# A change to a kernel

A Trainium2 kernel in raw Bass. Each change is traced through the code before it is run; then its result is given, and at the end why.

## The inputs

From the reference program:

~~~python
kernel_name = 'mk_prb_d1_jaxref_r4_38b7f1'
~~~

The reference program's inputs, by name, type and shape:

~~~text
L0_attn_x: float32 [2, 2048, 256]
L0_attn_time_decay: float32 [256]
L0_attn_time_first: float32 [256]
L0_attn_key_w: float32 [256, 256]
L0_attn_value_w: float32 [256, 256]
L0_attn_recep_w: float32 [256, 256]
L0_attn_out_w: float32 [256, 256]
L0_ffn_gate_w: float32 [8, 256]
L0_ffn_gate_b: float32 [8]
L0_ffn_w1: float32 [8, 256, 256]
L0_ffn_b1: float32 [8, 256]
L0_ffn_w3: float32 [8, 256, 256]
L0_ffn_b3: float32 [8, 256]
L0_ffn_w2: float32 [8, 256, 256]
L0_ffn_b2: float32 [8, 256]
L0_ffn_ws1: float32 [512, 256]
L0_ffn_bs1: float32 [512]
L0_ffn_ws3: float32 [512, 256]
L0_ffn_bs3: float32 [512]
L0_ffn_ws2: float32 [256, 512]
L0_ffn_bs2: float32 [256]
~~~

## The kernel

This version passes the check below. Parts that the changes do not touch are left out, as marked.

~~~python
from contextlib import ExitStack
import concourse.bass as bass
from concourse import mybir
F32 = mybir.dt.float32
F32R = mybir.dt.float32r
BF16 = mybir.dt.bfloat16
F16 = mybir.dt.float16
I32 = mybir.dt.int32
ALU = mybir.AluOpType
ACT = mybir.ActivationFunctionType
AX_X = mybir.AxisListType.X
ds = bass.ds
P = 128
B, T, C = 2, 2048, 256
TOK = B * T
E, TOPK = 8, 2
FF, SF = 256, 512
KC = C // P
KS = SF // P
TIMES = 256
STEP = B * TIMES
NSTEP = T // TIMES
Q = STEP // P
NT = TOK // P
HALF = TIMES // P
WALL = 2 * FF + C
# ... lines 27 to 33 stand in the diff
BATCH = 8
class At:
    def __init__(self, u, r, n):
        self.u, self.r, self.n = u, r, n
    def plus(self, d):
        q, r = divmod(self.r + d, self.n)
        return At(self.u + q if q else self.u, r, self.n)
    @property
    def i(self):
        return self.u * self.n + self.r
    def uses(self, bufs):
        assert self.n % bufs == 0
        return self.u * (self.n // bufs) + self.r // bufs
    def buf(self, bufs):
        return self.r % bufs
def at_least(eng, sem, value):
    if isinstance(value, int) and value <= 0:
        return
    eng.wait_ge(sem, value)
class Own:
    def __init__(self, eng, sem):
        self.eng, self.sem, self.n = eng, sem, 0
    def mark(self, ins):
        ins.then_inc(self.sem, 1)
        self.n += 1
    def wait(self):
        self.eng.wait_ge(self.sem, self.n)
    def link(self, ins):
        self.mark(ins)
        self.wait()
class OwnIn:
    def __init__(self, eng, sem, at, per, done=0):
        self.eng, self.sem, self.base, self.per, self.n = eng, sem, at.i * per + done, per, 0
    def mark(self, ins):
        ins.then_inc(self.sem, 1)
        self.n += 1
    def wait(self):
        self.eng.wait_ge(self.sem, self.base + self.n)
    def link(self, ins):
        self.mark(ins)
        self.wait()
    def close(self):
        assert self.n == self.per, (self.n, self.per)
def build(nc, x, decay, first, wvr, wo, gate_w, gate_b, w_all, w_first, b_all, ws13, bs1, bs3, ws2, out):
    xn_d = nc.dram_tensor("xn_rows", (TOK, C), F32, kind="Internal").ap()
    xT_d = nc.dram_tensor("xn_columns", (P, NSTEP, KC * STEP), F32, kind="Internal").ap()
    tab_d = nc.dram_tensor("mix_tables", (T // PIECE, P, 3, KC, PIECE), F32, kind="Internal").ap()
    nw_d = nc.dram_tensor("first_rows", (2 * E, 2 * FF), F32, kind="Internal").ap()
    y_d = nc.dram_tensor("expert_rows", (TILES * P, C), F32, kind="Internal").ap()
    with ExitStack() as kept:
# ... lines 84 to 90 stand in the diff
        vec_tf = sb("vec_tf", [P, KC], F32)
        vec_td = sb("vec_td", [P, KC], F32)
        y_stored = [kept.enter_context(nc.semaphore(f"y_stored{b}")) for b in range(2)]
        coef_stored = kept.enter_context(nc.semaphore("coef_stored"))
        with ExitStack() as experts:
            y = [sb(f"y{b}", [P, 2, C], F32, experts, "right") for b in range(2)]
# ... lines 97 to 109 stand in the diff
            vr_hi, vr_lo = (sb(f"vr_{s}", [P, KC, 2 * C], F32R) for s in ("hi", "lo"))
            col_hi0 = sb("col_hi0", [P, KC, STEP], F32R)
# ... lines 112 to 134 stand in the diff
                route_sync(sp)
                experts_sync(sp)
# ... lines 137 to 152 left out
            @block.vector
            def _(dve):
# ... lines 155 to 162 stand in the diff
        def bank(name, shape):
            return ctx.enter_context(nc.psum_tensor(name, shape, F32))
        def sem(name):
            return kept.enter_context(nc.semaphore(name))
        NN = 4
        MADE, BOTH, HIGH, LOW = 4, 6, 13, 2
        xT = [sb(f"xT{b}", [P, KC, STEP], F32) for b in range(NSTEP)]
        xin = [t[:].rearrange("p k n -> p (k n)").rearrange("p (q c) -> p q c", q=Q) for t in xT]
        late = sb("map0", [P, NT * E], F32)
# ... lines 172 to 178 stand in the diff
        w_parts = [w[:].rearrange("p e k n -> p (e k) n") for w in (w_hi, w_lo)]
        maps = [late] + [sb(f"map{n}", [P, NT * E], F32) for n in range(1, 4)]
        stats = [sb(f"stats{b}", [P, Q, 6], F32) for b in range(2)]
        mv = [sb(f"mv{b}", [P, Q, 2], F32) for b in range(2)]
# ... lines 183 to 188 left out
        GROUPS = [(0, 5), (5, NSTEP)]
# ... lines 190 to 199 left out
        before = sb("before", [P, P], BF16)
# ... lines 201 to 204 left out
        score = maps[0][:].rearrange("p (j e) -> p j e", e=E)
        work = maps[1][:].rearrange("p (j e) -> p j e", e=E)
        left = maps[3][:].rearrange("p (j e) -> p j e", e=E)
        work2 = maps[2][:].rearrange("p (j e) -> p j e", e=E)
        hots = sb("hots", [P, TOPK, NT, E], F32)
# ... lines 210 to 215 stand in the diff
        ntile_i = sb("ntile_i", [P, E + 1], I32)
        bounds = sb("bounds", [P, E + 1], F32)
        last_b = sb("last_b", [P, E], F16)
        tile_no = sb("tile_no", [P, TILES, E], F16)
        exp_f = sb("exp_f", [P, TILES], F32)
# ... lines 221 to 239 left out
        ps_w = [ps_G[0][:], ps_G[1][:]] + [ps_L[b][:].rearrange("p q n -> p (q n)") for b in range(2)]
# ... lines 241 to 249 left out
        s_both = sem("s_both")
# ... lines 251 to 257 left out
        s_wlo = sem("s_wlo")
# ... lines 259 to 268 left out
        s_Lg = sem("s_Lg")
        s_LT = sem("s_LT")
# ... lines 271 to 277 stand in the diff
        s_second = sem("s_second")
        s_gate = sem("s_gate")
# ... lines 280 to 284 left out
        s_tok = sem("s_tok")
# ... lines 286 to 352 left out
        def gpsimd(pool):
# ... lines 354 to 362 left out
            nc.gpsimd.affine_select(out=ident[:], in_=ident[:], compare_op=ALU.not_equal, fill=1.0,
                                    base=0, pattern=[[-1, P]], channel_multiplier=1).then_inc(s_const, 1)
            nc.gpsimd.affine_select(out=before_f[:], in_=ones_f[:], compare_op=ALU.is_ge, fill=0.0,
                                    base=0, pattern=[[-1, P]], channel_multiplier=1).then_inc(s_const, 1)
            nc.gpsimd.iota(lane_i[:], pattern=[[1, P]], base=0, channel_multiplier=0).then_inc(s_const, 1)
            nc.gpsimd.iota(tok_i[:].rearrange("p (i b h) -> p i b h", b=B, h=HALF),
                           pattern=[[TIMES, NSTEP], [T, B], [P, HALF]], base=-TOK // 2,
                           channel_multiplier=1).then_inc(s_const, 1)
            nc.gpsimd.iota(row_i[:], pattern=[[0, 1]], base=0, channel_multiplier=1).then_inc(s_const, 1)
            nc.gpsimd.iota(desc_i[:], pattern=[[-1, E]], base=E, channel_multiplier=0).then_inc(s_const, 1)
# ... lines 373 to 381 stand in the diff
            pool.dma_start(nw_d, w_neg[0:2 * E, :]).then_inc(s_negd, 16)
            pool.wait_ge(s_negd, 16)
# ... lines 384 to 386 left out
        def scalar(act):
            def root(a):
                act.wait_ge(s_var, a.i + 1)
                nc.scalar.activation(std[a.buf(2)][:], mv[a.buf(2)][:, :, 1], ACT.Sqrt, bias=eps[:]).then_inc(s_std, 1)
            def logit(g):
                act.wait_ge(s_L, g + 1)
                at_least(act, s_LT, g - 1)
                nc.scalar.activation(gated[g % 2][:], ps_G[g % 2][:], ACT.Identity, bias=gb[:]).then_inc(s_Lg, 1)
# ... lines 395 to 435 left out
            for i in range(2, NSTEP):
# ... lines 437 to 444 left out
                if i == 6:
                    act.wait_ge(s_neg, 1)
                    nc.scalar.activation(first_r[:], w_neg[:], ACT.Copy).then_inc(s_firsts, 1)
# ... lines 448 to 451 left out
            nc.scalar.activation(score[:], work[:], ACT.Exp).then_inc(s_exp, 1)
            act.wait_ge(s_second, 2)
            nc.scalar.activation(gates[:, 1, :], behind[:], ACT.Exp).then_inc(s_gate, 1)
# ... lines 455 to 457 left out
                made_lo(act, i)
                split(MADE + i)
# ... lines 460 to 469 stand in the diff
            def turn(a):
                pe.wait_ge(s_xn, a.i + 1)
                pe.wait_ge(s_xna, a.i + 1)
                at_least(pe, s_xT, a.i - 1)
                for k in range(KC):
                    for q in range(Q):
                        mm = nc.tensor.transpose(ps_T[a.buf(2)][k][:, q * P:(q + 1) * P],
                                                 xn[a.buf(NN)][:, q, k * P:(k + 1) * P], ident[:])
                mm.then_inc(s_T, 1)
# ... lines 479 to 546 left out
        def vector(dve):
# ... lines 548 to 614 left out
            def choose(n, first_step, last_step):
                t = slice(first_step * Q, last_step * Q)
                count = (last_step - first_step) * Q
                def wide(ap):
                    return ap[:, :, None].broadcast_to([P, count, E])
                dve.wait_ge(s_Lc, n + 1)
                own.link(nc.vector.tensor_reduce(red[:, t], logits[:, t], AX_X, ALU.max))
                ins = nc.vector.tensor_tensor(work[:, t], logits[:, t], wide(red[:, t]), ALU.subtract)
                ins.then_inc(s_shift, 1)
                dve.wait_ge(s_shift, n + 1)
# ... lines 625 to 632 stand in the diff
                dve.wait_ge(s_second, n + 1)
# ... lines 634 to 648 stand in the diff
                                    ALU.subtract).then_inc(s_firsts, 1)
            choose(0, 0, EARLY)
            take(len(GROUPS) - 1)
            choose(1, EARLY, NSTEP)
            own.link(nc.vector.tensor_tensor(mask[:], hot[0].rearrange("p j e -> p e j"),
                                             hot[1].rearrange("p j e -> p e j"), ALU.add))
            nc.vector.tensor_tensor_scan(out=upto[:].rearrange("p e j -> p (e j)"),
                                         data0=keep[:].rearrange("p e j -> p (e j)"),
                                         data1=mask[:].rearrange("p e j -> p (e j)"), initial=0.0,
                                         op0=ALU.mult, op1=ALU.add).then_inc(s_upto, 1)
# ... lines 659 to 680 left out
            for n in range(PAIRS // BATCH):
# ... lines 682 to 689 left out
                nc.vector.tensor_tensor(hot_in[n % 2][:], part_b[:, 1, sl][:, None, :].broadcast_to([P, P, BATCH]),
                                        lane_b[:], ALU.is_equal).then_inc(s_hot, 1)
                dve.wait_ge(s_hott, n + 1)
                tj = n * BATCH % NT
                nc.vector.tensor_tensor(hot_tok[n % 2], hot_tile[n % 2][:],
                                        tok_b[:, tj:tj + BATCH][:, None, :].broadcast_to([P, TILES, BATCH]),
                                        ALU.mult).then_inc(s_hotd, 1)
            dve.wait_ge(s_hotmm, PAIRS // BATCH)
            own.link(nc.vector.tensor_scalar(tok_f[:], ps_tok, float(TOK // 2), None, ALU.add))
            nc.vector.tensor_scalar(tile_tok[:], tok_f[:], 0.0, float(TOK - 1), ALU.max, ALU.min
                                    ).then_inc(s_tok, 1)
            own.link(nc.vector.tensor_tensor(
# ... lines 702 to 722 stand in the diff
        def bank(name, shape):
# ... lines 724 to 735 stand in the diff
        x_lo = [sb(f"x_lo{b}", [P, 2, KC, P], F32R) for b in range(2)]
# ... lines 737 to 747 left out
        decay = sb("decay_t", [P, KC, PIECE], F32)
# ... lines 749 to 754 left out
        ps_y = [bank(f"ps_y{b}", [P, 2, C]) for b in range(2)]
# ... lines 756 to 765 left out
        c_hlo = sem("c_hlo")
# ... lines 767 to 783 stand in the diff
        c_wlo = sem("c_wlo")
# ... lines 785 to 803 left out
        def sync(sp):
# ... lines 805 to 818 left out
            sp.wait_ge(s_tok, 1)
            for a in range(DUOS + 1):
# ... lines 821 to 829 left out
                if a == A_LOADS:
# ... lines 831 to 840 stand in the diff
                if a == 4 * LAST_V + 4:
                    assert (LAST_V - 1) % 2 == 0
                    sp.wait_ge(coef_stored, LAST_V * 16)
                    sp.dma_start(col0[:].rearrange("p k n -> p (k n)"), columns).then_inc(c_col, 16)
            sp.wait_ge(t_est, NPIECE * 16)
            sp.wait_ge(c_ld, len(loads) * 16)
        def gpsimd(pool):
            def gather(a):
                b, n = a % NG, tiles(a)
                at_least(pool, c_tx, a - NG + 1)
                for t in range(n):
                    pool.sem_inc(c_go, 1)
                    pool.indirect_dma_start(
                        out=xg[b][:, t, :], out_offset=None, in_=xn_d[:, :],
                        in_offset=bass.IndirectOffsetOnAxis(ap=tile_tok[:, first_tile(a) + t:first_tile(a) + t + 1], axis=0)
                    ).then_inc(c_gath[b], 16)
            def denominator(v):
# ... lines 858 to 865 left out
                nc.gpsimd.tensor_scalar(den[:], den[:], 1e-6, 2.0, ALU.add, ALU.mult).then_inc(t_den, 1)
            def factors(v):
                f = firsts[v % 2]
# ... lines 869 to 882 stand in the diff
                nc.gpsimd.tensor_tensor(lo[:], raw[:], hi[:].bitcast(F32), ALU.subtract).then_inc(c_wlo, 1)
            pool.wait_ge(s_tok, 1)
            for stored in s_xout:
                pool.wait_ge(stored, NSTEP // len(s_xout) * 32)
            AHEAD = NG + 2
            for a in range(AHEAD):
                gather(a)
            for a in range(DUOS):
# ... lines 891 to 902 stand in the diff
                    factors(v - 1)
                if r == 3 and v < NPIECE:
                    denominator(v)
        def tensor(pe):
            def experts(a):
# ... lines 908 to 925 left out
            def up(a, es):
# ... lines 927 to 930 left out
                for t in range(tiles(a)):
                    mm = three(ps_g[a % 2][:, t, :], x_hi[a % 2][:, t], x_lo[a % 2][:, t], es[t],
                               slice(0, 2 * FF), True)
                mm.then_inc(c_g, 1)
            def turn_h(a):
                pe.wait_ge(c_h, a + 1)
                at_least(pe, c_hlo, a)
                for t in range(tiles(a)):
                    for k in range(KC):
                        mm = nc.tensor.transpose(ps_h[:, t, k, :], hid[:, t, k * P:(k + 1) * P], ident[:])
# ... lines 941 to 948 stand in the diff
                               slice(2 * FF, WALL), True)
                mm.then_inc(c_y, 1)
            es = {}
# ... lines 952 to 963 stand in the diff
            es[1] = experts(1)
# ... lines 965 to 977 left out
        def scalar(act):
# ... lines 979 to 1003 left out
            def halves(v):
# ... lines 1005 to 1011 left out
                nc.scalar.activation(decay[:], dif[:, 1], ACT.Relu).then_inc(t_sides, 1)
            def exps(v):
                f = firsts[v % 2]
                act.wait_ge(t_sides, v + 1)
                nc.scalar.activation(decay[:], decay[:], ACT.Exp, scale=-1.0).then_inc(t_exp, 1)
                if v == 0:
                    act.wait_ge(t_feed, 2)
                for c in range(KC):
                    nc.scalar.activation(f[:, 0, c, :], f[:, 0, c, :], ACT.Exp, scale=-1.0, bias=feed[:, c:c + 1])
# ... lines 1021 to 1030 stand in the diff
                split_hi(act, i)
            cut_x(2)
            for a in range(DUOS):
# ... lines 1034 to 1041 left out
                    exps(v)
                if a > 0:
# ... lines 1044 to 1053 stand in the diff
                if a == DUOS - 2:
                    act.wait_ge(c_col, 16)
                    nc.scalar.activation(col[1][:], col0[:], ACT.Copy).then_inc(c_whi, 1)
            result(DUOS - 1)
        def vector(dve):
# ... lines 1059 to 1101 left out
            def scan_b(v):
# ... lines 1103 to 1107 left out
                for c in range(KC):
                    ins = nc.vector.tensor_tensor_scan(out=s_b[:, c, 1:PIECE + 1], data0=decay[:, c, :],
                                                       data1=one[:].broadcast_to([P, PIECE]), initial=s_b[:, c, 0:1],
                                                       op0=ALU.mult, op1=ALU.add)
                ins.then_inc(t_bb, 1)
            def invert(v, i):
                c, h = divmod(i, 2)
                part = den[:, c, h * (PIECE // 2):(h + 1) * (PIECE // 2)]
                dve.wait_ge(t_den, v + 1)
# ... lines 1117 to 1132 stand in the diff
            nc.vector.memset(s_p[:, :, 0:1], -10000.0)
            nc.vector.tensor_scalar(grow[:], vec_td[:], 0.0, None, ALU.max).then_inc(t_own, 1)
            dve.wait_ge(t_own, 1)
            nc.vector.tensor_scalar(feed[:], vec_td[:], -10000.0, None, ALU.add).then_inc(t_feed, 1)
            dve.wait_ge(t_feed, 1)
            nc.vector.tensor_scalar(feed[:], feed[:], 10000.0, 0.0, ALU.add, ALU.min).then_inc(t_feed, 1)
# ... lines 1139 to 1147 left out
            for a in range(DUOS):
# ... lines 1149 to 1177 left out
                if r == 2:
                    if 0 < v < NPIECE:
                        scan_b(v)
                    if 0 < v < NPIECE:
# ... lines 1182 to 1192 stand in the diff
        def bank(name, shape):
            return ctx.enter_context(nc.psum_tensor(name, shape, F32))
        def sem(name):
            return kept.enter_context(nc.semaphore(name))
        s13_hi, s13_lo = (sb(f"s13_{s}", [P, KC, 2 * SF], F32R) for s in ("hi", "lo"))
# ... lines 1198 to 1211 stand in the diff
        th = sb("th", [P, KC, B, TIMES], F32)
        rw = sb("rw", [P, KC, B, TIMES], F32)
        a_hi = sb("a_hi", [P, KC, STEP], F32R)
        a_lo = sb("a_lo", [P, KC, STEP], F32R)
# ... lines 1216 to 1221 left out
        ps_w = [bank(f"ps_w{b}", [P, STEP]) for b in range(4)]
        b_xT = [sem(f"b_xT{b}") for b in range(2)]
        b_res = [sem(f"b_res{b}") for b in range(2)]
        b_ost = [sem(f"b_ost{b}") for b in range(2)]
        b_gath = [sem(f"b_gath{b}") for b in range(2)]
        b_zero = sem("b_zero")
        b_idx = sem("b_idx")
        b_go = sem("b_go")
        b_whi = sem("b_whi")
# ... lines 1231 to 1237 stand in the diff
        b_rw = sem("b_rw")
        b_ahi = sem("b_ahi")
# ... lines 1240 to 1245 left out
        b_slo = sem("b_slo")
        b_o = sem("b_o")
# ... lines 1248 to 1254 stand in the diff
        LAST = At(NSTEP // 2 - 1, 1, 2)
        def steps(eng, body):
# ... lines 1257 to 1263 left out
        def sync(sp):
# ... lines 1265 to 1288 left out
            def step(a, first, left):
# ... lines 1290 to 1294 left out
                for b in range(B):
                    sp.wait_ge(b_fin, a.i * Q + (b + 1) * HALF)
                    sp.dma_start(ov[ds(a.i, 1), :, b, :, :].rearrange("o p h c -> p (o h) c"),
                                 res[a.buf(2)][:, b * HALF:(b + 1) * HALF, :]).then_inc(b_ost[a.buf(2)], 16)
                if left > 1:
                    load_rows(a.plus(2))
            steps(sp, step)
            for b in range(2):
                sp.wait_ge(b_ost[b], NSTEP // 2 * 32)
# ... lines 1304 to 1310 stand in the diff
                    for q in range(Q):
                        pool.indirect_dma_start(
# ... lines 1313 to 1330 stand in the diff
                nc.tensor.matmul(out, w_hi, x_hi, start=start, stop=False)
                nc.tensor.matmul(out, w_hi, x_lo, start=False, stop=False)
                return nc.tensor.matmul(out, w_lo, x_hi, start=False, stop=stop)
            def columns(out, hi, lo, n0, xh, xl):
                for k in range(KC):
                    mm = three(out, hi[:, k, n0:n0 + P], lo[:, k, n0:n0 + P], xh[:, k, :], xl[:, k, :],
                               k == 0, k == KC - 1)
                return mm
            def values(a):
# ... lines 1340 to 1345 left out
                for m in range(KC):
                    mm = columns(ps_r[:, m, :], vr_hi, vr_lo, C + m * P, x_hi[a.buf(2)], x_lo[a.buf(2)])
                mm.then_inc(b_r, 1)
            def shared(a):
                for m in range(KS):
# ... lines 1351 to 1354 left out
                    columns(ps_w[m % 2 * 2][:], s13_hi, s13_lo, m * P, x_hi[a.buf(2)], x_lo[a.buf(2)])
                    columns(ps_w[m % 2 * 2 + 1][:], s13_hi, s13_lo, SF + m * P, x_hi[a.buf(2)],
# ... lines 1357 to 1371 stand in the diff
                    pe.wait_ge(b_h, a.i * KS + KS - 1)
                    for q in range(early):
# ... lines 1374 to 1391 left out
            def step(a, first, left):
                values(a)
                if first:
                    pe.wait_ge(e_yc, DUOS)
                    pe.wait_ge(b_wlo, 1)
                else:
                    outputs(a.plus(-1))
                shared(a)
# ... lines 1400 to 1406 stand in the diff
            def cut_x(a):
                act.wait_ge(b_xT[a.buf(2)], (a.uses(2) + a.buf(2)) * 16)
                at_least(act, b_z, a.i * KS - KS)
                nc.scalar.activation(x_hi[a.buf(2)][:], xT[a.buf(2)][:], ACT.Copy).then_inc(b_xhi, 1)
# ... lines 1411 to 1451 left out
        def vector(dve):
            def wide(ap):
                return ap[:, :, None, :].broadcast_to([P, KC, B, TIMES])
# ... lines 1455 to 1479 left out
            def receive(a):
                dve.wait_ge(b_tanh, a.i + 1)
                at_least(dve, b_ahi, a.i)
                nc.vector.scalar_tensor_tensor(
                    out=rw[:].rearrange("p k b t -> p (k b t)"), in0=th[:].rearrange("p k b t -> p (k b t)"),
                    scalar=1.0, in1=part_a[:].rearrange("p k b t -> p (k b t)"), op0=ALU.add, op1=ALU.mult
                ).then_inc(b_rw, 1)
# ... lines 1487 to 1494 stand in the diff
                    ins = nc.vector.scalar_tensor_tensor(
                        out=res[buf][:, q, :], in0=yg[buf][:, k, q, :],
                        scalar=gates[:, k, ds(a.i * Q + q, 1)], in1=res[buf][:, q, :],
                        op0=ALU.mult, op1=ALU.add)
                if g % 2:
                    ins.then_inc(b_slot, 1)
            def add_outputs(a, q0=0, q1=Q):
                dve.wait_ge(b_slot, a.i * TOPK + TOPK)
                for q in range(q0, q1):
                    dve.wait_ge(b_o, a.i * Q + q + 1)
# ... lines 1505 to 1526 left out
            def step(a, first, left):
# ... lines 1528 to 1545 left out
                for m in range(KS):
# ... lines 1547 to 1551 left out
                    if m == (1 if left > 0 else KS - 1) and not first:
                        experts(a, 3)
                if first:
                    for g in range(TOPK * 2):
                        experts(a, g)
            dve.wait_ge(e_y, DUOS)
            nc.vector.memset(sa[:, :, 0:1], 0.0).then_inc(b_zero, 1)
            dve.wait_ge(b_zero, 1)
            for n, (raw, hi, lo) in enumerate(splits):
                dve.wait_ge(b_whi, n + 1)
                nc.vector.tensor_tensor(lo[:], raw[:], hi[:].bitcast(F32), ALU.subtract).then_inc(b_wlo, 1)
# ... lines 1563 to 1566 left out
def kernel(**inputs):
# ... lines 1568 to 1570 left out
    def get(name):
        return np.asarray(inputs[name])
# ... lines 1573 to 1578 left out
    bias = np.concatenate([get("L0_ffn_b1"), get("L0_ffn_b3")], axis=1)
    arrays = {
        "x": get("L0_attn_x"),
        "decay": by_partition(get("L0_attn_time_decay")),
        "first": by_partition(get("L0_attn_time_first")),
        "wvr": np.concatenate([cols("L0_attn_value_w"), cols("L0_attn_recep_w")], axis=1),
        "wo": cols("L0_attn_out_w"),
        "gate_w": by_partition(cols("L0_ffn_gate_w")),
# ... lines 1587 to 1593 stand in the diff
        "ws2": cols("L0_ffn_ws2"),
    }
    arrays = {k: np.ascontiguousarray(v) for k, v in arrays.items()}
# ... lines 1597 to 1603 left out
~~~

## The check

Each version is built for the chip and then run in the instruction-level simulator with its race detector on. The run must end, and the outputs must be finite and agree with the reference within bounds. A version can fail by a data race, a semaphore race, a deadlock, NaN or inf, wrong values, a read of memory that it has not written, or a refusal by the build. The simulator fills memory that was never written with NaN and refuses most reads of bytes that still belong to an earlier tile.

## Change 1, to the kernel above

~~~diff
--- before.py
+++ after.py
@@ -27,7 +27,6 @@
 TILES = TOK * TOPK // P + E - 1
 DUOS = -(-TILES // 2)
 EPS = 1e-5
-TERMS = 32
 PIECE = 256
 NPIECE = T // PIECE
 PAIRS = TOPK * NT
@@ -84,7 +83,9 @@
         def sb(name, shape, dt, stack=kept, side=None):
             return stack.enter_context(nc.sbuf_tensor(name, shape, dt, side=side))
         ident = sb("ident", [P, P], F32)
-        slots = sb("slots", [P, TOPK, NT], I32)
+        picks = sb("picks", [P, 2 * TOPK, NT], I32)
+        slots, bias_row = picks[:, 0:TOPK, :], picks[:, TOPK:2 * TOPK, :]
+        shared_b = sb("shared_b", [P, C], F32)
         gates = sb("gates", [P, TOPK, NT], F32)
         tile_tok = sb("tile_tok", [P, TILES], I32)
         tile_exp = sb("tile_exp", [P, TILES], I32)
@@ -97,13 +98,12 @@
             firsts1 = sb("firsts1", [P, 2, KC, PIECE], F32, experts, "right")
             w_hi = sb("w_hi", [P, E, KC, WALL], F32R, experts, "right")
             w_lo = sb("w_lo", [P, E, KC, WALL], F32R, experts, "right")
-            terms = sb("terms", [P, NT, TERMS], F32, experts, "right")
             lane_i = sb("lane_i", [P, P], I32, experts, "right")
             row_of1 = sb("row_of1", [P, E], I32, experts, "right")
             minus = sb("minus", [P, P], F32R, experts, "right")
             route_sync, route_gpsimd, route_tensor, route_scalar, route_vector, placed = route(
-                nc, kept, x, first, decay, vec_tf, vec_td, gate_w, gate_b, w_all, w_first, nw_d, xn_d, xT_d, ident, slots, gates,
-                  tile_tok, tile_exp, w_hi, w_lo, terms, lane_i, row_of1, minus)
+                nc, kept, x, first, decay, vec_tf, vec_td, gate_w, gate_b, w_all, w_first, nw_d, xn_d, xT_d, ident, slots, bias_row, gates,
+                  tile_tok, tile_exp, w_hi, w_lo, lane_i, row_of1, minus)
             raw_s13 = sb("raw_s13", [P, KC, 2 * SF], F32)
             raw_s2 = sb("raw_s2", [P, KS, C], F32)
             raw_o = sb("raw_o", [P, KC, C], F32)
@@ -112,23 +112,23 @@
             col_lo0 = sb("col_lo0", [P, KC, STEP], F32R)
             vec_b1 = sb("vec_b1", [P, KS], F32)
             vec_b3 = sb("vec_b3", [P, KS], F32)
-            rows = sb("rows", [P, Q, C], F32)
-            gT = sb("gT", [P, NSTEP, P], F32R)
-            rows_b = sb("rows_b", [P, Q, C], F32R)
+            col1 = sb("col1", [P, KC, STEP], F32)
+            col_hi1 = sb("col_hi1", [P, KC, STEP], F32R)
+            col_lo1 = sb("col_lo1", [P, KC, STEP], F32R)
             col0 = sb("col0", [P, KC, STEP], F32)
             raw_vr = sb("raw_vr", [P, KC, 2 * C], F32, experts, "right")
-            rows_hi = sb("rows_hi", [P, Q, C], F32R, experts, "right")
             experts_sync, experts_gpsimd, experts_tensor, experts_scalar, experts_vector, over = run_experts(
                 nc, kept, placed, xn_d, y_d, y, y_stored, firsts1, coef_stored, tab_d, vec_tf, vec_td, ident, tile_tok, tile_exp, w_hi, w_lo,
-                        terms, (rows, rows_hi, gT, rows_b), (raw_vr, vr_hi, vr_lo), (col0, col_hi0, col_lo0),
+                        (raw_vr, vr_hi, vr_lo), (col0, col_hi0, col_lo0),
                         [(vec_b1[:], bs1), (vec_b3[:], bs3),
                          (raw_s13[:], ws13.rearrange("(k p) n -> p k n", p=P)),
                          (raw_o[:], wo.rearrange("(k p) n -> p k n", p=P)),
-                         (raw_s2[:], ws2.rearrange("(k p) n -> p k n", p=P))], b_all,
+                         (raw_s2[:], ws2.rearrange("(k p) n -> p k n", p=P)),
+                         (shared_b[:], b_all[0:1, :].broadcast_to([P, C]))],
                         wvr.rearrange("(k p) n -> p k n", p=P), xT_d[:, 0, :])
         mix_sync, mix_gpsimd, mix_tensor, mix_scalar, mix_vector = mix(
-            nc, kept, over, x, xT_d, y_d, y_stored, coef_stored, tab_d, out, slots, gates, vr_hi, vr_lo, raw_s13, raw_o, raw_s2,
-            col0, col_hi0, col_lo0, vec_b1, vec_b3, gT, rows_b)
+            nc, kept, over, x, xT_d, y_d, y_stored, coef_stored, tab_d, out, picks, b_all, shared_b, gates, vr_hi, vr_lo, raw_s13,
+            raw_o, raw_s2, (col0, col1), (col_hi0, col_hi1), (col_lo0, col_lo1), vec_b1, vec_b3)
         with nc.Block() as block:
             @block.sync
             def _(sp):
@@ -155,8 +155,8 @@
                 route_vector(dve)
                 experts_vector(dve)
                 mix_vector(dve)
-def route(nc, kept, x, first, decay, vec_tf, vec_td, gate_w, gate_b, w_all, w_first, nw_d, xn_d, xT_d, ident, slots, gates,
-          tile_tok, tile_exp, w_hi, w_lo, terms, lane_i, row_of1, minus):
+def route(nc, kept, x, first, decay, vec_tf, vec_td, gate_w, gate_b, w_all, w_first, nw_d, xn_d, xT_d, ident, slots, bias_row, gates,
+          tile_tok, tile_exp, w_hi, w_lo, lane_i, row_of1, minus):
     with ExitStack() as ctx:
         def sb(name, shape, dt):
             return ctx.enter_context(nc.sbuf_tensor(name, shape, dt))
@@ -172,7 +172,6 @@
         early = sb("early", [P, 1], F32)
         gb = sb("gb", [P, 1], F32)
         mask = sb("mask", [P, E, NT], BF16)
-        dense = sb("dense", [P, NT, E], F32)
         xn = [sb(f"xn{b}", [P, Q, C + 1], F32) for b in range(NN)]
         ARRIVAL = [0, 1, 4, 5, 2, 3] + list(range(6, E * KC))
         AHEAD, BESIDE = 2, (1, 2, 1, 2, 1, 2, 1, 2)
@@ -210,6 +209,7 @@
         hot = [hots[:, k] for k in range(TOPK)]
         spread = sb("spread", [P, TOPK, NT, E], F32)
         red = sb("red", [P, NT], F32)
+        rank = sb("rank", [P, TOPK, NT], F32)
         keep = sb("keep", [P, E, NT], F32)
         upto = sb("upto", [P, E, NT], BF16)
         place = maps[3][:].rearrange("p (j e) -> p j e", e=E)
@@ -271,7 +271,7 @@
         s_Lc = sem("s_Lc")
         s_xout = [sem(f"s_xout{b}") for b in range(NN)]
         s_Tout = sem("s_Tout")
-        s_terms = sem("s_terms")
+        s_ready = sem("s_ready")
         s_dve = sem("s_dve")
         s_shift = sem("s_shift")
         s_exp = sem("s_exp")
@@ -373,9 +373,6 @@
             for b in range(2):
                 nc.gpsimd.memset(gated[b][:], 0.0).then_inc(s_const, 1)
             nc.gpsimd.memset(ntile_i[:, 0:1], 0).then_inc(s_const, 1)
-            nc.gpsimd.memset(terms[:], 0.0).then_inc(s_terms, 1)
-            pool.wait_ge(s_terms, 1)
-            nc.gpsimd.memset(terms[:, :, 3 * E:3 * E + 2], 1.0).then_inc(s_terms, 1)
             pool.wait_ge(s_negl, 32)
             nc.gpsimd.tensor_scalar(w_neg[:], w_neg[:], -1.0, None, ALU.mult).then_inc(s_neg, 1)
             pool.wait_ge(s_neg, 1)
@@ -460,10 +457,6 @@
             nc.scalar.activation(early[:], gb[:], ACT.Silu)
             for i in range(MADE + 4, HIGH):
                 split(i)
-            act.wait_ge(s_terms, 3)
-            for n in (0, 2):
-                ins = nc.scalar.activation(terms[:, :, n * E:(n + 1) * E].bitcast(F32R), dense[:], ACT.Copy)
-            ins.then_inc(s_terms, 1)
             for i in range(4, BOTH):
                 made_lo(act, i)
         def tensor(pe):
@@ -625,8 +618,8 @@
                 own.link(nc.vector.scalar_tensor_tensor(
                     out=work2[:, t], in0=work[:, t], scalar=0.0,
                     in1=desc[:, None, :].broadcast_to([P, count, E]), op0=ALU.is_equal, op1=ALU.mult))
-                own.link(nc.vector.tensor_reduce(red[:, t], work2[:, t], AX_X, ALU.max))
-                own.link(nc.vector.tensor_tensor(hot[0][:, t], work2[:, t], wide(red[:, t]), ALU.is_equal))
+                own.link(nc.vector.tensor_reduce(rank[:, 0, t], work2[:, t], AX_X, ALU.max))
+                own.link(nc.vector.tensor_tensor(hot[0][:, t], work2[:, t], wide(rank[:, 0, t]), ALU.is_equal))
                 own.link(nc.vector.scalar_tensor_tensor(out=left[:, t], in0=hot[0][:, t], scalar=-3e38,
                                                         in1=work[:, t], op0=ALU.mult, op1=ALU.add))
                 nc.vector.tensor_reduce(behind[:, t], left[:, t], AX_X, ALU.max).then_inc(s_second, 1)
@@ -634,15 +627,11 @@
                 own.link(nc.vector.tensor_tensor(work2[:, t], left[:, t], wide(behind[:, t]), ALU.is_equal))
                 own.link(nc.vector.tensor_tensor(work2[:, t], work2[:, t],
                                                  desc[:, None, :].broadcast_to([P, count, E]), ALU.mult))
-                own.link(nc.vector.tensor_reduce(red[:, t], work2[:, t], AX_X, ALU.max))
-                own.link(nc.vector.tensor_tensor(hot[1][:, t], work2[:, t], wide(red[:, t]), ALU.is_equal))
+                own.link(nc.vector.tensor_reduce(rank[:, 1, t], work2[:, t], AX_X, ALU.max))
+                own.link(nc.vector.tensor_tensor(hot[1][:, t], work2[:, t], wide(rank[:, 1, t]), ALU.is_equal))
             def share():
                 dve.wait_ge(s_exp, 1)
                 own.mark(nc.vector.tensor_reduce(red[:], score[:], AX_X, ALU.add))
-            def scaled():
-                own.link(nc.vector.reciprocal(gates[:, 0, :], red[:]))
-                own.link(nc.vector.tensor_tensor(score[:], score[:],
-                                                 gates[:, 0, :][:, :, None].broadcast_to([P, NT, E]), ALU.mult))
             dve.wait_ge(s_xn, NSTEP)
             dve.wait_ge(s_firsts, 1)
             nc.vector.tensor_tensor(first_r[32:P // 2, :], w_neg[32:P // 2, :], first_r[32:P // 2, :].bitcast(F32),
@@ -702,21 +691,17 @@
                 tile_no[:, :, 0:E - 1], lane_b[:, 0:TILES, 0:E - 1],
                 last_b[:, None, 0:E - 1].broadcast_to([P, TILES, E - 1]), ALU.is_ge))
             own.link(nc.vector.tensor_reduce(exp_f[:], tile_no[:, :, 0:E - 1], AX_X, ALU.add))
-            own.link(nc.vector.tensor_copy(tile_exp[:], exp_f[:]))
-            scaled()
-            dve.wait_ge(s_terms, 2)
-            nc.vector.tensor_tensor(dense[:], score, mask[:].rearrange("p e j -> p j e"), ALU.mult).then_inc(s_terms, 1)
+            nc.vector.tensor_copy(tile_exp[:], exp_f[:]).then_inc(s_ready, 1)
+            own.link(nc.vector.reciprocal(gates[:, 0, :], red[:]))
             dve.wait_ge(s_gate, 1)
             nc.vector.tensor_tensor(gates[:, 1, :], gates[:, 1, :], gates[:, 0, :], ALU.mult)
-            dve.wait_ge(s_terms, 4)
-            nc.vector.tensor_tensor(terms[:, :, E:2 * E], dense[:], terms[:, :, 0:E], ALU.subtract
-                                    ).then_inc(s_terms, 1)
+            nc.vector.tensor_scalar(bias_row, rank[:], 1.0, float(E), ALU.max, ALU.min).then_inc(s_ready, 1)
             for i in range(LOW):
                 split_lo(dve, i)
-        return sync, gpsimd, tensor, scalar, vector, (s_tok, s_xout, s_terms, s_Tout, (s_wlo, s_both, BOTH),
+        return sync, gpsimd, tensor, scalar, vector, (s_tok, s_xout, s_ready, s_Tout, (s_wlo, s_both, BOTH),
                                                    (HIGH, LOW), (split_hi, split_lo, store_columns))
 def run_experts(nc, kept, placed, xn_d, y_d, y, y_stored, firsts1, coef_stored, tab_d, vec_tf, vec_td, ident, tile_tok, tile_exp,
-                w_hi, w_lo, terms, bias, vr, col, loads, b_all, wvr, columns):
+                w_hi, w_lo, vr, col, loads, wvr, columns):
     with ExitStack() as ctx:
         def sb(name, shape, dt):
             return ctx.enter_context(nc.sbuf_tensor(name, shape, dt))
@@ -724,12 +709,9 @@
             return ctx.enter_context(nc.psum_tensor(name, shape, F32))
         def sem(name):
             return kept.enter_context(nc.semaphore(name))
-        s_tok, s_xout, s_terms, s_Tout, (s_wlo, s_both, BOTH), (HIGH, LOW), route_parts = placed
+        s_tok, s_xout, s_ready, s_Tout, (s_wlo, s_both, BOTH), (HIGH, LOW), route_parts = placed
         split_hi, split_lo, store_columns = route_parts
         raw_vr, col0 = vr[0], col[0]
-        rows, rows_hi, gT, rows_b = bias
-        row32 = sb("row32", [P, 1], I32)
-        is_lo = sb("is_lo", [P, 3], F32)
         NG = 4
         xg = [sb(f"xg{b}", [P, 2, C], F32) for b in range(NG)]
         x_hi = [sb(f"x_hi{b}", [P, 2, KC, P], F32R) for b in range(2)]
@@ -767,17 +749,7 @@
         c_y = sem("c_y")
         c_yc = sem("c_yc")
         c_ld = sem("c_ld")
-        c_turn = sem("c_turn")
-        c_gT = sem("c_gT")
-        c_zero = sem("c_zero")
-        c_rows = sem("c_rows")
-        c_rhi = sem("c_rhi")
-        c_iota = sem("c_iota")
-        c_mask = sem("c_mask")
-        c_own = sem("c_own")
-        c_rowsb = sem("c_rowsb")
         A_COLS, A_LOADS = 3, 12
-        A_ZERO, A_ROWS, A_HI, A_LO = 13, 18, 22, 24
         c_vr = sem("c_vr")
         c_col = sem("c_col")
         c_whi = sem("c_whi")
@@ -831,10 +803,6 @@
                     sp.wait_ge(s_Tout, NSTEP * 16)
                 if A_LOADS <= a < A_LOADS + len(loads):
                     sp.dma_start(*loads[a - A_LOADS]).then_inc(c_ld, 16)
-                if a == A_ROWS:
-                    sp.wait_ge(c_zero, 1)
-                    for q in range(Q):
-                        sp.dma_start(rows[TERMS * q:TERMS * q + 3 * E + 2, q, :], b_all).then_inc(c_rows, 16)
                 if a == 4 * LAST_V + 1:
                     sp.wait_ge(t_sides, NPIECE)
                     sp.dma_start(raw_vr[:], wvr).then_inc(c_vr, 16)
@@ -869,14 +837,6 @@
                 pool.wait_ge(t_rec, v + 1)
                 nc.gpsimd.tensor_tensor(f, f, den[:, None].broadcast_to([P, 2, KC, PIECE]),
                                         ALU.mult).then_inc(t_coef, 1)
-            def low_rows():
-                pool.wait_ge(c_rhi, 1)
-                pool.wait_ge(c_mask, 4)
-                nc.gpsimd.tensor_scalar(rows[:], rows[:], is_lo[:, 1:2], None, ALU.mult)
-                nc.gpsimd.tensor_scalar(rows_hi[:], rows_hi[:].bitcast(F32), is_lo[:, 2:3], None, ALU.mult
-                                        ).then_inc(c_own, 1)
-                pool.wait_ge(c_own, 1)
-                nc.gpsimd.tensor_tensor(rows_b[:], rows[:], rows_hi[:].bitcast(F32), ALU.add).then_inc(c_rowsb, 1)
             def cut(n, parts):
                 raw, hi, lo = parts
                 pool.wait_ge(c_whi, n + 1)
@@ -891,12 +851,6 @@
                 v, r = divmod(a, 4)
                 if a + AHEAD < DUOS:
                     gather(a + AHEAD)
-                if a == A_ZERO:
-                    pool.wait_ge(s_Tout, NSTEP * 16)
-                    nc.gpsimd.memset(rows[:], 0.0).then_inc(c_zero, 1)
-                    nc.gpsimd.iota(row32[:], pattern=[[0, 1]], base=0, channel_multiplier=1).then_inc(c_iota, 1)
-                if a == A_LO:
-                    low_rows()
                 if r == 1 and v == NPIECE:
                     cut(0, vr)
                 if r == (1 if v == NPIECE else 2) and 0 < v <= NPIECE:
@@ -941,8 +895,6 @@
                 mm.then_inc(c_th, 1)
             def down(a, es):
                 pe.wait_ge(c_hlo, a + 1)
-                if a < 2:
-                    pe.wait_ge(c_gT, a + 1)
                 at_least(pe, c_yc, a - 1)
                 for t in range(tiles(a)):
                     mm = three(ps_y[a % 2][:, t, :], h_hi[a % 2][:, t], h_lo[a % 2][:, t], es[t],
@@ -952,12 +904,7 @@
             pe.wait_ge(s_tok, 1)
             turn_x(0)
             pe.wait_ge(s_both, BOTH)
-            pe.wait_ge(s_terms, 5)
-            for i in range(NSTEP):
-                mm = nc.tensor.transpose(ps_y[i // 4][:].rearrange("p t c -> p (t c)")[:, i % 4 * P:(i % 4 + 1) * P],
-                                         terms[:, i * Q:(i + 1) * Q, :].rearrange("p q n -> p (q n)"), ident[:])
-                if i % 4 == 3:
-                    mm.then_inc(c_turn, 1)
+            pe.wait_ge(s_ready, 1)
             es[0] = experts(0)
             up(0, es[0])
             turn_x(1)
@@ -1021,10 +968,6 @@
                 nc.scalar.activation(f[:, 1], f[:, 1], ACT.Exp, scale=-1.0).then_inc(t_exp_f, 1)
             act.wait_ge(s_tok, 1)
             cut_x(0)
-            for h in range(2):
-                act.wait_ge(c_turn, h + 1)
-                nc.scalar.activation(gT[:, 4 * h:4 * h + 4, :].rearrange("p j n -> p (j n)"),
-                                     ps_y[h][:].rearrange("p t c -> p (t c)"), ACT.Copy).then_inc(c_gT, 1)
             silu(0)
             cut_x(1)
             for i in range(HIGH, E * KC):
@@ -1044,10 +987,6 @@
                     result(a - 1)
                 if r == 0 and 0 < v < NPIECE:
                     halves(v)
-                if a == A_HI:
-                    act.wait_ge(c_rows, 16 * Q)
-                    act.wait_ge(c_zero, 1)
-                    nc.scalar.activation(rows_hi[:], rows[:], ACT.Copy).then_inc(c_rhi, 1)
                 if a == DUOS - 4:
                     act.wait_ge(c_vr, 16)
                     nc.scalar.activation(vr[1][:], raw_vr[:], ACT.Copy).then_inc(c_whi, 1)
@@ -1117,16 +1056,7 @@
                 ins = nc.vector.reciprocal(part, part)
                 if i == 2 * KC - 1:
                     ins.then_inc(t_rec, 1)
-            def low_mask():
-                own = Own(dve, c_mask)
-                dve.wait_ge(c_iota, 1)
-                own.link(nc.vector.tensor_scalar(row32[:], row32[:], TERMS - 1, None, ALU.bitwise_and))
-                nc.vector.tensor_scalar(is_lo[:, 0:1], row32[:], float(3 * E + 1), None, ALU.is_equal)
-                own.link(nc.vector.tensor_scalar(is_lo[:, 1:2], row32[:], float(2 * E), None, ALU.is_ge))
-                own.link(nc.vector.tensor_tensor(is_lo[:, 1:2], is_lo[:, 1:2], is_lo[:, 0:1], ALU.subtract))
-                own.mark(nc.vector.tensor_scalar(is_lo[:, 2:3], is_lo[:, 1:2], -2.0, 1.0, ALU.mult, ALU.add))
             dve.wait_ge(s_tok, 1)
-            dve.wait_ge(s_terms, 5)
             nc.vector.memset(zero[:], 0.0)
             nc.vector.memset(one[:], 1.0)
             nc.vector.memset(s_b[:, :, 0:1], 0.0).then_inc(t_carry, 1)
@@ -1182,11 +1112,9 @@
                         invert(v - 1, 3)
                 if r == 3 and v < LAST_V:
                     differences(v + 1)
-                if a == A_ZERO + 2:
-                    low_mask()
-        return sync, gpsimd, tensor, scalar, vector, (c_y, c_yc, c_wlo, c_gT, c_rowsb)
-def mix(nc, kept, over, x, xT_d, y_d, y_stored, coef_stored, tab_d, out, slots, gates, vr_hi, vr_lo, raw_s13, raw_o, raw_s2,
-        col0, col_hi0, col_lo0, vec_b1, vec_b3, gT, rows_b):
+        return sync, gpsimd, tensor, scalar, vector, (c_y, c_yc, c_wlo, (c_ld, len(loads)), s_ready)
+def mix(nc, kept, over, x, xT_d, y_d, y_stored, coef_stored, tab_d, out, picks, b_all, shared_b, gates, vr_hi, vr_lo, raw_s13, raw_o,
+        raw_s2, xT, x_hi, x_lo, vec_b1, vec_b3):
     with ExitStack() as ctx:
         def sb(name, shape, dt):
             return ctx.enter_context(nc.sbuf_tensor(name, shape, dt))
@@ -1198,14 +1126,10 @@
         o_hi, o_lo = (sb(f"o_{s}", [P, KC, C], F32R) for s in ("hi", "lo"))
         s2_hi, s2_lo = (sb(f"s2_{s}", [P, KS, C], F32R) for s in ("hi", "lo"))
         splits = ((raw_s13, s13_hi, s13_lo), (raw_o, o_hi, o_lo), (raw_s2, s2_hi, s2_lo))
-        xT = [col0, sb("col1", [P, KC, STEP], F32)]
-        x_hi = [col_hi0, sb("col_hi1", [P, KC, STEP], F32R)]
-        x_lo = [col_lo0, sb("col_lo1", [P, KC, STEP], F32R)]
         res = [sb(f"res{b}", [P, Q, C], F32) for b in range(2)]
         yg = [sb(f"yg{b}", [P, TOPK, Q, C], F32) for b in range(2)]
-        picked = [sb(f"rows{b}", [P, TOPK, Q], I32) for b in range(2)]
+        picked = [sb(f"rows{b}", [P, 2 * TOPK, Q], I32) for b in range(2)]
         sa = sb("sa", [P, KC * B, TIMES + 1], F32)
-        g_now = [sb(f"g_now{b}", [P, P], F32R) for b in range(2)]
         table = [sb(f"table{b}", [P, 3, KC, TIMES], F32) for b in range(2)]
         part_a = sb("part_a", [P, KC, B, TIMES], F32)
         part_v = sb("part_v", [P, KC, B, TIMES], F32)
@@ -1231,7 +1155,8 @@
         b_wlo = sem("b_wlo")
         b_xhi = sem("b_xhi")
         b_xlo = sem("b_xlo")
-        b_gc = sem("b_gc")
+        b_rows = [sem(f"b_rows{b}") for b in range(2)]
+        b_bias = sem("b_bias")
         b_v = sem("b_v")
         b_r = sem("b_r")
         b_tanh = sem("b_tanh")
@@ -1248,7 +1173,7 @@
         b_fin = sem("b_fin")
         b_a = sem("b_a")
         b_slot = sem("b_slot")
-        e_y, e_yc, e_wlo, e_gT, e_rows = over
+        e_y, e_yc, e_wlo, (e_ld, loaded), s_ready = over
         xv = x.rearrange("b (i h p) c -> i p b h c", h=HALF, p=P)
         ov = out.rearrange("b (i h p) c -> i p b h c", h=HALF, p=P)
         MIX = 5
@@ -1304,7 +1229,7 @@
         def gpsimd(pool):
             def gather(a):
                 at_least(pool, b_slot, a.i * TOPK - TOPK)
-                nc.gpsimd.tensor_copy(picked[a.buf(2)][:], slots[:, :, ds(a.i * Q, Q)]).then_inc(b_idx, 1)
+                nc.gpsimd.tensor_copy(picked[a.buf(2)][:], picks[:, :, ds(a.i * Q, Q)]).then_inc(b_idx, 1)
                 pool.wait_ge(b_idx, a.i + 1)
                 pool.sem_inc(b_go, 1)
                 for k in range(TOPK):
@@ -1313,18 +1238,32 @@
                             out=yg[a.buf(2)][:, k, q, :], out_offset=None, in_=y_d[:, :],
                             in_offset=bass.IndirectOffsetOnAxis(ap=picked[a.buf(2)][:, k, q:q + 1], axis=0)
                         ).then_inc(b_gath[a.buf(2)], 16)
-            def pick(a):
-                at_least(pool, b_o, a.i * Q - Q)
-                nc.gpsimd.tensor_copy(g_now[a.buf(2)][:], gT[:, ds(a.i, 1), :].rearrange("p o n -> p (o n)")
-                                      ).then_inc(b_gc, 1)
+            def add_biases(a):
+                pool.wait_ge(b_gath[a.buf(2)], (a.uses(2) + 1) * 16 * TOPK * Q)
+                pool.sem_inc(b_go, 1)
+                for k in range(TOPK):
+                    for q in range(Q):
+                        pool.indirect_dma_start(
+                            out=yg[a.buf(2)][:, k, q, :], out_offset=None, in_=b_all,
+                            in_offset=bass.IndirectOffsetOnAxis(ap=picked[a.buf(2)][:, TOPK + k, q:q + 1], axis=0),
+                            compute_op=ALU.add
+                        ).then_inc(b_rows[a.buf(2)], 16)
+            def add_shared(a):
+                pool.wait_ge(b_res[a.buf(2)], (a.uses(2) + 1) * 32)
+                nc.gpsimd.tensor_tensor(res[a.buf(2)][:], res[a.buf(2)][:],
+                                        shared_b[:, None, :].broadcast_to([P, Q, C]), ALU.add).then_inc(b_bias, 1)
+            def prepare(a):
+                gather(a)
+                add_biases(a)
+                add_shared(a)
             def step(a, first, left):
-                pick(a)
                 if left > 0:
-                    gather(a.plus(1))
+                    prepare(a.plus(1))
             for b in range(2):
                 pool.wait_ge(y_stored[b], (DUOS + 1 - b) // 2 * 16)
-            gather(At(0, 0, 2))
-            pool.wait_ge(e_gT, 2)
+            pool.wait_ge(s_ready, 2)
+            pool.wait_ge(e_ld, loaded * 16)
+            prepare(At(0, 0, 2))
             steps(pool, step)
         def tensor(pe):
             def three(out, w_hi, w_lo, x_hi, x_lo, start, stop):
@@ -1357,15 +1296,12 @@
                             x_lo[a.buf(2)]).then_inc(b_z, 1)
             def outputs(a, last=False):
                 def mixed(q):
-                    nc.tensor.matmul(ps_w[q][:, 0:C], g_now[a.buf(2)][:], rows_b[:, q, :],
-                                     start=True, stop=False)
                     for k in range(KC):
                         three_rows(ps_w[q][:, 0:C], a_hi, a_lo, k, slice(q * P, (q + 1) * P), o_hi, o_lo,
-                                   False, False)
+                                   k == 0, False)
                 def hidden(q, m):
                     return three_rows(ps_w[q][:, 0:C], s_hi, s_lo, m, slice(q * P, (q + 1) * P), s2_hi, s2_lo,
                                       False, m == KS - 1)
-                pe.wait_ge(b_gc, a.i + 1)
                 pe.wait_ge(b_alo, a.i + 1)
                 early = 2 if last else 0
                 if last:
@@ -1400,7 +1336,6 @@
                 if first:
                     pe.wait_ge(b_wlo, 3)
             pe.wait_ge(e_wlo, 2)
-            pe.wait_ge(e_rows, 1)
             steps(pe, step)
             outputs(LAST, last=True)
         def scalar(act):
@@ -1487,8 +1422,8 @@
             def experts(a, g):
                 buf, k = a.buf(2), g // 2
                 if g == 0:
-                    dve.wait_ge(b_res[buf], (a.uses(2) + 1) * 32)
-                    dve.wait_ge(b_gath[buf], (a.uses(2) + 1) * 16 * TOPK * Q)
+                    dve.wait_ge(b_bias, a.i + 1)
+                    dve.wait_ge(b_rows[buf], (a.uses(2) + 1) * 16 * TOPK * Q)
                 if g == 2:
                     dve.wait_ge(b_slot, a.i * TOPK + 1)
                 for q in (g % 2 * 2, g % 2 * 2 + 1):
@@ -1587,7 +1522,7 @@
         "gate_b": get("L0_ffn_gate_b"),
         "w_all": np.concatenate([np.concatenate([up[:, 1:], bias[:, None]], axis=1), cols("L0_ffn_w2")], axis=2),
         "w_first": up[:, 0],
-        "b_all": np.concatenate([get("L0_ffn_b2")] * 3 + [get("L0_ffn_bs2")[None]] * 2, axis=0),
+        "b_all": np.concatenate([get("L0_ffn_bs2")[None], get("L0_ffn_b2")[::-1]], axis=0),
         "ws13": np.concatenate([cols("L0_ffn_ws1"), cols("L0_ffn_ws3")], axis=1),
         "bs1": by_partition(get("L0_ffn_bs1")),
         "bs3": by_partition(get("L0_ffn_bs3")),
~~~

### Trace

**Step 1. Hunks in order.**
- `TERMS` goes. `slots` becomes the first half of `picks` [P,4,32] I32, and `bias_row` is the second half. `shared_b` [P,C] is new.
- `terms` (4096 B) and `rows_hi` leave the right side. `rows`, `gT` and `rows_b` leave the left, replaced by `col1`, `col_hi1` and `col_lo1`, 4096 B each as before. `loads` gains a sixth entry.
- Route: `dense` goes and `rank` [P,2,32] arrives. `s_terms` becomes `s_ready`. The pool memsets of `terms` and the ACT copies go.
- Route vector: ranks are kept. `scaled` goes. `tile_exp` increments `s_ready`, and `bias_row` is written with a second increment.
- Experts: `low_rows`, `low_mask`, the `ps_y` transposes, the `gT` copies and their semaphores go.
- Mix: `picked` grows to [P,4,Q]. `g_now` goes. `add_biases` and `add_shared` are new, with `b_rows` and `b_bias`. The first output matmul becomes `k == 0`.
- Host: `b_all` is [bs2; b2 reversed], 9 rows.

**Step 2. Is the row index right?** `desc_i` is `base=E`, step -1, giving 8..1, so expert e has rank 8-e. Row 1 of `b_all` is b2[7], and row r is b2[8-r]. Expert 0 gives row 8 = b2[0]; expert 7 gives row 1 = b2[7]. The clamp to 1..8 stays inside the 9 rows. `tensor_scalar` reads F32 `rank` and writes I32 `bias_row`, both [P,2,32]. Both choices store different slots (`rank[:, 0, t]`, `rank[:, 1, t]`), each linked; the two calls cover columns 0..19 and 20..31, so all of `rank` is written.

**Step 3. Removed red reuse.** `red` still holds row maxima in `choose`, then `share()` writes the sum under `own.mark`. Later `own.link` waits cover it before `reciprocal(gates[:, 0, :], red[:])`. That reciprocal is linked before `gates[:, 1, :]` is multiplied. The own counter is counted in Python, so fewer links shift no constant.

**Step 4. `s_ready`.** Value 1 comes from the `tile_exp` copy, value 2 from `bias_row`. Between them DVE waits for the reciprocal, and the VectorE queue is strict FIFO according to the Trainium skill's page on PSUM. PE waits 1 before `experts(0)`, which reads `tile_exp`. Pool waits 2 before copying `picks`. `slots` was written earlier on DVE, so value 2 covers it as well.

**Step 5. DVE's own wait on `s_terms` 5 is gone: are `gates` still safe?** The multiply has no increment. The skill's VectorE page warns that a same-engine read needs a semaphore. The first reader is `experts` in mix, after `dve.wait_ge(b_bias, a.i + 1)`. The pool posted that after `s_ready` 2, whose DVE instruction follows the multiply. Ordered.

**Step 6. ACT no longer waits for DVE after `s_tok`. Can it write over route tensors still being read?** ACT's first write in the experts part is `cut_x(0)` into `x_hi[0]`, released by PE's `turn_x(0)`, before `s_ready`. DVE may still read `tile_no`, `exp_f`, `red` and `rank`. Offsets from the end of the kept vectors, left side:
- Experts: raw_s13 8192, raw_s2 4096, raw_o 2048, vr 8192, col_hi0/lo0 8192, b1/b3 16, col1 group 12288, col0 4096 come to about 47120. xg adds 8192, about 55310. `x_hi[0]` is about 55310..57360.
- Route: xT 32768, late 1024, early and gb, mask 512, xn 4*4112 = 16448, three maps 3072, stats and mv 256 come to about 54090. Unprinted tensors follow, then `before` 256, `hots` 2048 and `spread` 2048. `red` therefore starts no lower than about 58440, with `rank`, `exp_f` and `tile_no` above it.

These do not meet `x_hi[0]`. `lane_b` is declared in omitted lines, so its place cannot be stated.

**Step 7. Later ACT writes.** `silu(0)` and `cut_x(1)` follow. `silu(0)` needs `up(0)`, which needs `x_lo[0]` from DVE, and that sits behind the `rank` read in DVE's queue. So everything from there on is behind `bias_row`. The `xg` gathers cover xn, maps 1..3 and stats, none of which is read in the printed DVE lines after `s_tok`. `late` and `mask` lie under `col1` and `col_hi1`, written only in mix.

**Step 8. PE in the experts part.** The `c_gT` wait guarded `ps_y` against the ACT read of the transposes. Those transposes are gone, and `at_least(pe, c_yc, a - 1)` still guards reuse. `e_rows` guarded only `rows_b`.

**Step 9. Loads.** There are six at a = 12..17, with DUOS = 36 (TILES = 71). `shared_b` is in kept memory. Pool waits `e_ld` for 96 before reading it, the full count of 16 per DMA.

**Step 10. Space.** Kept gains 1280 B. Mix loses `g_now` (1024), and its three col tensors moved to kept in place of an equal amount. Experts lose 8192 on the right. Growth is small.

**Step 11. `gather` and `add_biases` by numbers.** a=0: eight gathers give `b_gath[0]` = 128, and the wait is (0+1)*16*2*4 = 128. Eight accumulating DMAs follow to distinct [P,C] pieces, giving `b_rows[0]` = 128; DVE waits 128. a=2: `b_slot` ≥ 2, meaning `experts(0)` has finished, and it had waited for `b_rows[0]` 128, so `yg[0]` and `picked[0]` are free. a=7: `b_gath[1]` reaches 4*128 = 512. The accumulates read their destination, and the full `b_gath` wait precedes them, as the skill's DMA page demands. They are issued from GpSimd, F32 to F32, which that page allows; repeated source rows are permitted.

**Step 12. `add_shared`.** Pool waits `b_res[buf]` (uses+1)*32, then rewrites `res` in place: all SBUF, legal on GpSimd. DVE waits `b_bias` a+1. The store follows `b_fin`, after DVE's additions.

**Step 13. Could the in-order pool deadlock?** `prepare(a+1)` needs `experts(a-1)` done (`b_slot` 2a) and `res` for a+1, loaded after the store of a-1. `experts(a-1)` needs `b_bias` a, posted by `prepare(a-1)` earlier. The store of a-1 needs outputs a-1 and `experts(a-1)`, neither of which needs `prepare(a+1)`. DVE's `experts(a)` previously waited for the same `b_res`. No cycle. At the last step, `left > 0` is false and nothing is prepared.

**Step 14. Early `yg`/`picked` writes over experts memory.** Pool waits for both `y_stored` at 18*16, the last `result`, behind all PE, ACT and DVE expert work that feeds it.

**Step 15. PE outputs.** `three_rows(..., k == 0, False)` starts each `ps_w[q]` group where the `g_now` matmul did, and `m == KS - 1` still closes it. The `b_gc` wait protected only `g_now`. Bias totals: g0*b2+g1*b2 through `yg`, bs2 through `res`. The same sum as before.

**Step 16. Weighing.** No printed line yields a fault. The riskiest new access is the accumulating gather into `yg`, closed by `pool.wait_ge(b_gath[a.buf(2)], ...)` before it and `b_rows` after. Residual doubt lies in the omitted `lane_b` address against `x_hi[0]`. The forecast is a pass.

Verdict before the run: it passes the check (chance of passing: 80 in 100).

### Result

The version failed with a data race.

~~~text
RaceCondition: Single-core race (core 0)
WRITE(sa) without proper synchronization with prior op READ(raw_vr) which is Pool instruction #137, but this WRITE is only synchronized with Pool instructions through #136.
Prior Instruction I-892 :  PL TensorTensor wait:S[c_whi]>=1 out=[dt.float32r@vr_lo_set:[[1024, 128], [1, 1024]]] in=[dt.float32@raw_vr_set:[[1024, 128], [1, 1024]], dt.float32@vr_hi_set:[[1024, 128], [1, 1024]]] op=AluOpType.subtract  update:S[c_wlo]++1
Current Instruction I-8690 : DVE Memset wait:S[c_y]>=36 out=[dt.float32@sa_set:[[1028, 128], [257, 4]]] mode=Const constant=0  update:S[b_zero]++1
~~~

## Trying a fix

The memset of `sa` in `mix` overwrites bytes that Pool instruction #137, `cut(0, vr)`, may still read as `raw_vr`. The memset waits only for `c_y` at 36, which covers Pool through #136; the cut's completion goes to `c_wlo`, which only `pe.wait_ge(e_wlo, 2)` is seen to await in `mix`. The layout brought them together: without `terms`, `raw_vr` lies 4096 bytes higher on the right, while `sa` drops 10944 on the left (12288 less for the moved column tensors, 1280 more kept, 64 more `picked`). A repair can order the cut before the memset. A DVE wait on `e_wlo` does so without moving a tensor. Count 2 serves whichever engine makes the other increment, likely in left-out lines. `yg[1]` likely meets `raw_vr` too, but Pool's `b_idx` wait covers its gathers.

~~~diff
--- before.py
+++ after.py
@@ -1491,4 +1491,5 @@
                         experts(a, g)
             dve.wait_ge(e_y, DUOS)
+            dve.wait_ge(e_wlo, 2)
             nc.vector.memset(sa[:, :, 0:1], 0.0).then_inc(b_zero, 1)
             dve.wait_ge(b_zero, 1)
~~~

With `e_wlo` at 2, the cut has finished reading `raw_vr` before `sa` is written. PE already needs the same total before its steps, and its two increments belong to the experts part, so the added wait should close no cycle. No tensor or count changes. The remaining risk is a second overlap: `res` and `yg` also moved down, onto other expert temporaries, and the waits of the left-out sync and ACT lines cannot be read. A pass is still the likelier outcome. Chance of passing: 72 in 100.

The patched version passed the check.

The run confirms the missing order: with the added wait the version passes, and this cures the fault, though it was not run on a chip. Only the first cut touches `raw_vr`, but a count of 1 might be the other increment, so the wait has to ask for 2; the source of the other increment is a guess at left-out lines, as is the remark on `yg[1]`, which rests on the partition size. DVE gives up starting the memset beside Pool's cut.

## Why change 1 failed

Engines synchronize only through semaphores, as the Trainium skill states, so reused bytes need a wait that covers their old reader. Before the change, `sa` likely lay inside `w_lo`, whose PE reads `dve.wait_ge(e_y, DUOS)` covers; PE's expert work never needed the cut at a = 33. On a chip a late Pool could read zeros from `raw_vr` and spoil `vr_lo`; how often is not known.

The trace in hindsight. The place no step visited is `sa` over experts memory. Step 10 noted the moved tensors and closed with "Growth is small": it treated layout as a capacity question. The shifts of `sa` and of `raw_vr` were computable from printed shapes, yet no mix tensor was mapped against the right-side tensors.

Step 14 claimed the last `result` is "behind all PE, ACT and DVE expert work that feeds it". That holds as far as it goes, but Pool's `cut` feeds no `result`. `yg` escapes because Pool's own copy into `picked` and its `b_idx` wait come behind the cut; beyond `yg` and `picked` no mix tensor was examined. The same question put to `dve.wait_ge(e_y, DUOS)` shows that PE's completion says nothing of `cut(0, vr)`.

Step 6 did this kind of mapping for route against experts only, and slightly miscounted: `vec_b1` and `vec_b3` take 32 B, so the sizes in the left block sum to 47136 B, not about 47120. Its conclusion is unaffected. Step 7 puts `mask` under `col_hi1`, but by the same offsets it ends inside `col1`; nothing follows from that either. Step 16's "No printed line yields a fault" was false: the memset, its wait and the cut are all printed.

To carry over. When a change adds, removes, resizes or moves tensors in stacked scopes that reuse SBUF, recompute which old tensors each first write of the next phase now covers, from both ends of memory. Then check that the waits before it cover every old reader and writer, including work off the main result path.
